# A change to a kernel

A Trainium2 kernel in raw Bass. Each change is traced through the code before it is run; then its result is given, and at the end why.

## The inputs

The reference program's inputs, by name, type and shape:

~~~text
x: float32 [2, 2048, 512]
condB_tauraws: float32 [2]
cond_256: float32 [2, 128]
condB_bn2: float32 [2]
cond_1024: float32 [2, 512]
itok_B_0_30: int32 [2]
itok_B_0_8: int32 [2]
itok_B_0_7: int32 [2]
L0_cond_tau_ctx: float32 []
L0_cond_Wg: float32 [512, 1024]
L0_cond_bg: float32 [512]
L0_cond_Wn1: float32 [128, 512]
L0_cond_bn1: float32 [128]
L0_cond_Wsoma: float32 [512, 512]
L0_cond_bsoma: float32 [512]
L0_cond_Wtemp: float32 [512, 512]
L0_cond_btemp: float32 [512]
L0_cond_Wout: float32 [512, 512]
L0_cond_gamma: float32 [512]
L0_cond_beta: float32 [512]
L1_cond_W: float32 [32, 512, 512]
L1_cond_b: float32 [32, 512]
L2_cond_W1: float32 [10, 512, 128]
L2_cond_b1: float32 [10, 128]
L2_cond_W2: float32 [10, 128, 512]
L2_cond_b2: float32 [10, 512]
L2_cond_gamma: float32 [10, 512]
L2_cond_beta: float32 [10, 512]
L3_cond_weight: float32 [8, 512, 512]
L3_cond_bias: float32 [8, 512]
~~~

## The kernel

This version passes the check below. Parts that the changes do not touch are left out, as marked.

~~~python
from contextlib import ExitStack
import concourse.bass as bass
from concourse import mybir
P = 128
BLK = 512
ALU = mybir.AluOpType
ACT = mybir.ActivationFunctionType
F32 = mybir.dt.float32
F32R = mybir.dt.float32r
I32 = mybir.dt.int32
U16 = mybir.dt.uint16
EPS = 1e-5
def after(engine, semaphore, count):
    if not isinstance(count, int) or count > 0:
        engine.wait_ge(semaphore, count)
def residual_chain_kernel(nc: bass.Bass, t: dict, out: bass.AP):
    B, SEQ, E = t["x"].shape
    NC = E // P
    NBLK = B * SEQ // BLK
    PER_SEQ = SEQ // BLK
    TILES = BLK // P
# ... lines 22 to 24 left out
    LAST = NBLK - 1
    BY_TOKEN = NBLK - 2
    assert NC == 4 and TILES == 4 and D == 2 and B == 2 and H == P and A == P and NBLK == 8
# ... lines 28 to 30 left out
    n_scratch = nc.dram_tensor("n_scratch", (NBLK, P, TILES, E), F32, kind="Internal").ap()
    xt_scratch = nc.dram_tensor("xt_scratch", (NBLK, P, NC, BLK), F32, kind="Internal").ap()
    mod_rows = nc.dram_tensor("mod_scratch", (D, BLK), F32, kind="Internal").ap()
    with ExitStack() as ctx:
# ... lines 35 to 48 left out
        x_pairs, x_planes = sb("x_pairs", [P, NC, BLK]), sb("x_planes", [P, NC, BLK])
# ... lines 50 to 66 left out
        cols = {n: col_all[:, a:a + s] for (n, _), a, s in zip(vectors, firsts, sizes)}
# ... lines 68 to 86 left out
        pt = [ctx.enter_context(nc.psum_tensor(f"pt{i}", [P, 512], F32)) for i in range(2)]
        pc = [ctx.enter_context(nc.psum_tensor(f"pc{i}", [P, 512], F32)) for i in range(2)]
        pm = [ctx.enter_context(nc.psum_tensor(f"pm{i}", [P, 512], F32)) for i in range(4)]
# ... lines 90 to 101 left out
        l1_in = [[sem(f"l1_in{b}{half}") for half in range(2)] for b in range(B)]
        l2_in, l3_in = ([sem(f"{n}{b}") for b in range(B)] for n in ("l2_in", "l3_in"))
        lw_in, b3_in = sem("lw_in"), sem("b3_in")
        yn_in, yx_in = sem("yn_in"), sem("yx_in")
# ... lines 106 to 125 left out
        (y_sum, y_lo, x2_lo, hid_lo, ln2_stats, ln2_mv, x3_sum, x3_lo, out_ready) = (
            sem(n) for n in ("y_sum", "y_lo", "x2_lo", "hid_lo", "ln2_stats", "ln2_mv", "x3_sum", "x3_lo",
                             "out_ready"))
        ln2_rstd, stats_seen = sem("ln2_rstd"), sem("stats_seen")
        l1_hi, l1_lo, l2_hi, l2_lo, l3_hi, l3_lo = (
            sem(n) for n in ("l1_hi", "l1_lo", "l2_hi", "l2_lo", "l3_hi", "l3_lo"))
        l1_eye, l3_eye, l3_turned, bias_done = (sem(n) for n in ("l1_eye", "l3_eye", "l3_turned", "bias_done"))
        def l1_w(b):
            return (wg_h[:, NC:2 * NC, :], wg_l[:, NC:2 * NC, :]) if b == 0 else (wo_h[:, :, :], wo_l[:, :, :])
# ... lines 135 to 142 left out
        l1_raw = [x_planes, stage_b]
        l2_raw = [mod[:, :, :], gate[:, :, :]]
        l3_raw = stage_b[:, :, :]
        def adapter_parts(b):
            return [(l2_raw[b][:, 0, :].rearrange("p (k a) -> p k a", k=NC),) + w1_w(b),
                    (l2_raw[b][:, 1, :],) + w2_w(b)]
        def n_tile(i, k):
            return (x_planes if isinstance(i, int) and i == 1 else x_pairs)[:, k, :]
# ... lines 151 to 162 left out
        def x3_of(j):
            return x_planes if turned_by_pe(j) else stage_b
        pairs16 = x_pairs[:, :, :].rearrange("p k q -> p (k q)").bitcast(U16).rearrange("p (g q) -> p g q", q=BLK)
        planes16 = x_planes[:, :, :].rearrange("p k q -> p (k q)").bitcast(U16).rearrange(
# ... lines 167 to 202 left out
        def turns_y(i):
            return BY_TOKEN <= i + 1 < NBLK
        def l3_bank(j, k):
            if turns_y(j + 2):
# ... lines 207 to 211 left out
        def _(sp):
            def load_weight(n):
                _, src, raw = L0W[n]
# ... lines 215 to 218 left out
                sp.dma_start(raw[:, :, :], src).then_inc(weight_in[n], 16)
# ... lines 220 to 222 left out
            def turn_x(i, ready, count):
                after(sp, ready, count)
                sp.dma_start(pairs16, x_halves[bass.ds(i * BLK, BLK), :], transpose=True).then_inc(x_turned, 16)
            def spread(done):
                for half in range(2):
                    for s in range(2):
                        sp.dma_start(planes16[64 * s:64 * s + 64, :, half, :],
                                     pairs16[half::2, s::2, :]).then_inc(done, 16)
            def spread_x(i, ready, count):
                sp.wait_ge(x_turned, i * 16)
                after(sp, ready, count)
# ... lines 234 to 260 left out
            for (_, src), a, s in zip(vectors, firsts, sizes):
# ... lines 262 to 283 left out
            which = [sp.value_load(idx[0:1, n:n + 1], min_val=0, max_val=m)
                     for n, m in enumerate([31, 31, 9, 9, 7, 7])]
# ... lines 286 to 293 left out
            def load_l1_half(b, half):
                src = t["L1_cond_W"][bass.ds(cat(b), 1)].rearrange("a (k p) o -> p (a k) o", p=P)
                part = slice(2 * half, 2 * half + 2)
                sp.dma_start(l1_raw[b][:, part, :], src[:, part, :]).then_inc(l1_in[b][half], 16)
            def load_l2(b):
                sp.dma_start(l2_raw[b][:, 0, :].rearrange("p (k a) -> p k a", k=NC),
                             t["L2_cond_W1"][bass.ds(lang(b), 1)].rearrange(
                                 "a (k p) h -> p (a k) h", p=P)).then_inc(l2_in[b], 16)
                sp.dma_start(l2_raw[b][:, 1, :], t["L2_cond_W2"][bass.ds(lang(b), 1)].rearrange(
                    "a p o -> (a p) o")).then_inc(l2_in[b], 16)
            def load_l3(b):
                sp.dma_start(l3_raw, t["L3_cond_weight"][bass.ds(subj(b), 1)].rearrange(
                    "a (k p) c -> p (a k) c", p=P)).then_inc(l3_in[b], 16)
            def load_b3(b):
                sp.dma_start(mod[:, b, :], t["L3_cond_bias"][bass.ds(subj(b), 1), :].rearrange(
                    "a c -> (a c)").partition_broadcast(P)).then_inc(b3_in, 16)
            def load_n_half(i, dest, half):
                part = slice(2 * half, 2 * half + 2)
                sp.dma_start(dest, block_of(n_scratch, i)[:, part, :]).then_inc(yn_in, 16)
            def load_xt_half(i, half):
# ... lines 314 to 320 stand in the diff
                sp.wait_ge(y_lo, i * NC)
                for half in range(2):
                    load_xt_half(i, half)
            def store_out(j, k):
                sp.wait_ge(out_ready, j * TILES + k + 1)
                sp.dma_start(tile_of(out_tiles, j, k), out_tile(j, k)).then_inc(out_done[k % 2], 16)
            def move_n2(j):
                sp.wait_ge(n2_squares, j * TILES)
                if j == 1:
                    sp.wait_ge(x3_lo, NC)
                else:
                    sp.wait_ge(n2_scaled, (j - 1) * NC)
                for q in range(4):
                    for a in range(4):
                        part, tok = slice(32 * a, 32 * a + 32), slice(P * a, P * a + P)
                        sp.dma_start(x_planes[32 * q:32 * q + 32, :, tok],
                                     squares_q[part, :, q, :]).then_inc(n2_in, 16)
            turn_n(LAST - 2)
            spread_n(LAST - 2)
            store_xt(LAST)
            with nc.allow_non_contiguous_dma(reason="bias columns, a few hundred words"):
                for b in range(B):
                    sp.dma_start(seq["b1"][:, b, :], cols_of(t["L1_cond_b"], cat(b))).then_inc(lw_in, 16)
                    sp.dma_start(seq["lb1"][:, b, 0:1], cols_of(t["L2_cond_b1"], lang(b))).then_inc(lw_in, 16)
                    for n, src in (("b2", "L2_cond_b2"), ("gamma2", "L2_cond_gamma"), ("beta2", "L2_cond_beta")):
                        sp.dma_start(seq[n][:, b, :], cols_of(t[src], lang(b))).then_inc(lw_in, 16)
            sp.wait_ge(n_spread, (LAST - 1) * 64)
            for half in range(2):
                load_n_half(0, x_pairs[:, 2 * half:2 * half + 2, :], half)
            store_n(LAST - 2)
            load_l1_half(0, 0)
            load_l1_half(0, 1)
# ... lines 353 to 362 stand in the diff
            store_n(LAST - 1)
            sp.wait_ge(temp_hi, NBLK * NC)
            sp.wait_ge(temp_lo, NBLK * NC)
            load_l3(0)
# ... lines 367 to 372 stand in the diff
            load_b3(1)
# ... lines 374 to 385 stand in the diff
            store_out(0, 0)
            load_y(3)
            store_out(0, 1)
            for i in range(2, NBLK):
                move_n2(i - 1)
                if i == 2:
                    load_y(4)
                    store_out(0, 2)
                    store_out(0, 3)
                    continue
                store_out(i - 2, 0)
                store_out(i - 2, 1)
                if i + 2 < NBLK:
                    load_y(i + 2)
                store_out(i - 2, 2)
# ... lines 401 to 404 left out
            for s in range(2):
                sp.wait_ge(out_done[s], 16 * 2 * NBLK)
        @block.gpsimd
        def _(pool):
# ... lines 409 to 417 left out
            for n, src in enumerate(("itok_B_0_30", "itok_B_0_8", "itok_B_0_7")):
                pool.dma_start(idx[0:1, 2 * n:2 * n + 2], t[src].rearrange("(a k) -> a k", a=1)).then_inc(idx_in, 16)
            eps, minus_half, minus_three, half = (const[:, q, :] for q in range(4))
            for c, value in ((eps, EPS), (minus_half, -0.5), (minus_three, -3.0), (half, 0.5)):
                nc.gpsimd.memset(c, value).then_inc(pool_step, 1)
            pool.wait_ge(pool_step, 5)
            def norm_scale(at, j, have_mv, done, between=None):
# ... lines 425 to 427 left out
                nc.gpsimd.tensor_tensor(nbias[:, :], mv[:, :, 0], half, ALU.mult).then_inc(pool_step, 1)
# ... lines 429 to 447 left out
            def norm2_scale(j):
                norm_scale(j * 8 + (5 + NBLK * 8), j, ln2_mv, ln2_rstd)
            def carry_context(i, k):
                pool.wait_ge(ctx_scan, i * NC + NC)
                nc.gpsimd.tensor_tensor(carry[:, 0, :], ctx_t[:, :, BLK - 1],
                                        keep[:, k:k + 1].to_broadcast([P, NC]),
                                        ALU.mult).then_inc(ctx_carry, 1)
            def carry_traces(i, m, k):
                pool.wait_ge(traces, i * (D * NC) + (m + 1) * D)
                nc.gpsimd.tensor_tensor(carry[:, 1:1 + D, m], stage_b[:, m % 2::2, BLK - 1],
                                        keep[:, k:k + 1].to_broadcast([P, D]),
                                        ALU.mult).then_inc(tr_carry, 1)
            def add_eye(chunks, first, eye):
                for q, chunk in enumerate(chunks):
                    o = slice((first + q) * P, (first + q + 1) * P)
                    nc.gpsimd.tensor_tensor(chunk[:, o], chunk[:, o], ident[:, :], ALU.add).then_inc(eye, 1)
            def l1_residual(b):
# ... lines 465 to 473 stand in the diff
            def step(i, first=False, ends=False, last=False):
                k = 0 if ends else 1
                carry_context(i, k)
# ... lines 477 to 486 stand in the diff
                    norm1_scale(i - 1, lambda: carry_traces(i, 2, k))
                carry_traces(i, 3, k)
            pool.wait_ge(setup_v, 4)
            step(0, first=True)
            with pool.Fori(1, PER_SEQ - 1) as i:
                step(i)
            step(PER_SEQ - 1, ends=True)
            with pool.Fori(PER_SEQ, LAST) as i:
                step(i)
            step(LAST, last=True)
# ... lines 497 to 516 stand in the diff
            def product(acc, pairs, start=True, stop=True):
                n = len(pairs)
                for q, (ah, al, bh, bl) in enumerate(pairs):
                    nc.tensor.matmul(acc, ah, bh, start=start and q == 0, stop=False)
                    nc.tensor.matmul(acc, ah, bl, start=False, stop=False)
                    last = nc.tensor.matmul(acc, al, bh, start=False, stop=stop and q == n - 1)
                return last
            def turn(acc, sources, stop=True):
                for q, src in enumerate(sources):
                    last = nc.tensor.matmul(acc[:, q * P:(q + 1) * P], src, ident[:, :], is_transpose=True,
                                            start=(q == 0), stop=stop and (q == 3), skip_group_check=True)
                return last
            def out_cols(m):
                return slice(m * P, (m + 1) * P)
            def prepare(n, chunks):
                pe.wait_ge(weight_in[n], 16)
                raw = L0W[n][2]
                for k in chunks:
# ... lines 535 to 538 left out
                    pieces = ([raw[:, 0, out_cols(q)] for q in range(4)] if n == WN1 else
                              [raw[:, q, out_cols(k)] for q in range(4)])
                    turn(pm[c % 4], pieces).then_inc(w_turned, 1)
            def prepare_behind(lists, m):
                for n, chunks in lists[m]:
                    prepare(n, chunks)
# ... lines 545 to 552 left out
            def of_x(wh, wl, at, o):
                return [(wh[:, at + c, o], wl[:, at + c, o], x_h[:, c, :], x_l[:, c, :]) for c in range(NC)]
            def first_products():
# ... lines 556 to 559 left out
                for q, (ah, al, bh, bl) in enumerate(pairs):
# ... lines 561 to 569 left out
                for q, (ah, al, bh, bl) in enumerate(pairs):
                    last = nc.tensor.matmul(pt[0][:, :], al, bh, start=False, stop=(q == NC - 1))
                last.then_inc(h1_mm, 1)
                pe.wait_ge(xcopy, TILES)
                for q, pair in enumerate(of_x(wg_h, wg_l, NC, out_cols(0))):
                    pe.wait_ge(w_hi, W_BEFORE[WGC] + q + 1)
                    pe.wait_ge(w_lo, W_BEFORE[WGC] + q + 1)
                    last = product(u_bank[0][:, :], [pair], start=(q == 0), stop=(q == NC - 1))
                last.then_inc(u_mm, 1)
# ... lines 579 to 610 left out
            def temp_product(j, chunks):
                for c in chunks:
                    pe.wait_ge(temp_hi, j * NC + (c + 1))
                    pe.wait_ge(temp_lo, j * NC + (c + 1))
                    for m in range(NC):
# ... lines 616 to 620 left out
                        last = nc.tensor.matmul(pm[m][:, :], wt_l[:, c, o], t_h[:, c, :], start=False,
                                                stop=(c == NC - 1))
                        if c == NC - 1:
                            last.then_inc(wt_mm, 1)
            def out_product(j, k):
                tok = out_cols(k)
                for c in range(NC):
# ... lines 628 to 630 left out
                    last = product(pm[k][:, :], [(s_h[:, c, tok], s_l[:, c, tok], wo_h[:, c, :], wo_l[:, c, :])],
                                   start=(c == 0), stop=(c == NC - 1))
                last.then_inc(wo_mm, 1)
# ... lines 634 to 684 left out
            with pe.Fori(2, NBLK) as i:
# ... lines 686 to 692 left out
            def turn_y(i, c):
                if c == 0:
                    pe.wait_ge(yn_in, i * 32 + 32)
                    pe.wait_ge(out_ready, (i - 3) * TILES)
                if c >= 2:
                    pe.wait_ge(y_sum, i * NC + (c - 1))
                turn(pt[c % 2], [n_tile(i, k)[:, out_cols(c)] for k in range(TILES)]).then_inc(ty_done, 1)
            def l1_product(i, b, m):
# ... lines 701 to 709 left out
                wh, wl = l1_w(b)
                product(l1_bank(i, m)[:, :], of_x(wh, wl, 0, out_cols(m))).then_inc(l1_mm, 1)
            def w1_product(i, b):
                pe.wait_ge(l2_hi, b * 2 + 2)
                pe.wait_ge(l2_lo, b * 2 + 2)
                pe.wait_ge(x2_hi, i * NC + NC - 1)
                pe.wait_ge(x2_lo, i * NC + NC - 1)
                wh, wl = w1_w(b)
                c_h, c_l = x2_parts_of(i)
                pairs = [(wh[:, c, :], wl[:, c, :], c_h[:, c, :], c_l[:, c, :]) for c in range(NC)]
# ... lines 720 to 724 left out
            def xx_product(i, b, k):
# ... lines 726 to 730 left out
                if k < 3 and i >= 2 and turns_y(i):
                    pe.wait_ge(out_ready, (i - 2) * TILES + k + 1)
                tok = out_cols(k)
                turn(pm[k], [x2_of(i)[:, c, tok] for c in range(NC)], stop=False)
                wh, wl = w2_w(b)
                hh, hl = h_h[:, tok], h_l[:, tok]
                nc.tensor.matmul(pm[k][:, :], hh, wh, start=False, stop=False, skip_group_check=True)
                nc.tensor.matmul(pm[k][:, :], hl, wh, start=False, stop=False, skip_group_check=True)
                nc.tensor.matmul(pm[k][:, :], hh, wl, start=False, stop=True,
                                 skip_group_check=True).then_inc(xx_mm, 1)
            def turn_n2(j):
                pe.wait_ge(n2_act, n2_acts(j))
                pe.wait_ge(n2_dve, 2 if j == 0 else 4)
                for c in range(NC):
                    turn(n2_bank(j, c), [stage_a[:, k, out_cols(c)] for k in range(TILES)]).then_inc(tn_done, 1)
            def l3_tile(j, k):
                b = j // PER_SEQ
                if turns_y(j + 2) and k < 3:
                    pe.wait_ge(n2_act, n2_acts(j + 1))
                elif turns_y(j + 2):
                    pe.wait_ge(y_sum, (j + 3) * NC + 3)
# ... lines 752 to 757 stand in the diff
                wh, wl = l3_w(b)
                ch, cl = x3_parts_of(j)
                for c in range(NC):
                    if k == 0:
                        pe.wait_ge(x3_hi, j * NC + c + 1)
                        pe.wait_ge(x3_lo, j * NC + c + 1)
                    last = product(l3_bank(j, k)[:, :], [(ch[:, c, tok], cl[:, c, tok], wh[:, c, :], wl[:, c, :])],
                                   start=(c == 0), stop=(c == NC - 1))
                last.then_inc(l3_mm, 1)
            def first_step2():
                for m in range(1, NC):
                    l1_product(1, 0, m)
                turn_n2(0)
                w1_product(1, 0)
                pe.wait_ge(l3_hi, NC)
                pe.wait_ge(l3_lo, NC)
# ... lines 774 to 793 left out
            def step2(i):
                b = i // PER_SEQ
                l1_product(i, b, 0)
                l1_product(i, b, 1)
                if turns_y(i):
# ... lines 799 to 802 left out
                if turns_y(i):
# ... lines 804 to 812 left out
            def last_blocks():
# ... lines 814 to 818 left out
                wh, wl = l3_w(1)
                for c in range(NC):
                    pe.wait_ge(x3_hi, LAST * NC + c + 1)
                    pe.wait_ge(x3_lo, LAST * NC + c + 1)
                    for k in range(TILES):
                        if c == 0:
                            pe.wait_ge(out_ready, (LAST - 1) * TILES + k + 1)
                        tok, bank = out_cols(k), l3_bank(LAST, k)
                        nc.tensor.matmul(bank[:, :], t_h[:, c, tok], wh[:, c, :], start=(c == 0), stop=False)
                        nc.tensor.matmul(bank[:, :], t_h[:, c, tok], wl[:, c, :], start=False, stop=False)
                        last = nc.tensor.matmul(bank[:, :], t_l[:, c, tok], wh[:, c, :], start=False,
                                                stop=(c == NC - 1))
                        if c == NC - 1:
                            last.then_inc(l3_mm, 1)
            temp_product(LAST, range(NC))
            pe.wait_ge(l1_hi, NC)
            pe.wait_ge(l1_lo, NC)
            pe.wait_ge(soma_g, NBLK * NC)
# ... lines 837 to 856 left out
            pe.wait_ge(l1_hi, 2 * NC)
            pe.wait_ge(l1_lo, 2 * NC)
            for i in range(PER_SEQ, NBLK):
# ... lines 860 to 862 left out
        def _(act):
            def prepare(n, chunks):
                for k in chunks:
                    c = W_BEFORE[n] + k
                    hi, _ = w_dest(n, k)
                    act.wait_ge(w_turned, c + 1)
                    nc.scalar.activation(hi, pm[c % 4][:, :], ACT.Identity, scale=W_SCALE[n]).then_inc(w_hi, 1)
            def prepare_behind(lists, m):
                for n, chunks in lists[m]:
                    prepare(n, chunks)
# ... lines 873 to 951 left out
            def linear_hi(b, chunks):
                for k in chunks:
                    act.wait_ge(l1_eye, b * NC + k + 1)
                    nc.scalar.activation(l1_w(b)[0][:, k, :], l1_raw[b][:, k, :], ACT.Identity).then_inc(l1_hi, 1)
            def traces_part(i, last=False):
                z_tanh(i, 0)
                z_tanh(i, 1)
                if last:
                    act.wait_ge(u_mm, NBLK * NC)
# ... lines 961 to 964 left out
                if not last:
# ... lines 966 to 968 left out
                if not last:
                    weave_x(i + 1, 2)
                soma_gelu(i, 0)
                if not last:
# ... lines 973 to 980 left out
                if not last:
                    for c in range(NC):
                        x_hi_part(i + 1, c)
            def step(i, last=False):
# ... lines 985 to 992 left out
                traces_part(i, last)
# ... lines 994 to 1037 left out
            with act.Fori(2, LAST) as i:
                step(i)
            step(LAST, last=True)
            def adapter_hi(b):
                act.wait_ge(l2_in[b], 32)
                for raw, wh, _ in adapter_parts(b):
                    nc.scalar.activation(wh, raw, ACT.Identity).then_inc(l2_hi, 1)
# ... lines 1045 to 1047 left out
            def y_hi_part(i, c):
                act.wait_ge(y_sum, i * NC + (c + 1))
                if c == 0:
                    after(act, l1_mm, i * NC)
                nc.scalar.activation(x_h[:, c, :], ctx_t[:, c, :], ACT.Identity,
                                     bias=cols["beta"][:, c:c + 1]).then_inc(y_hi, 1)
            def x2_parts(i, m):
                b = i // PER_SEQ
                act.wait_ge(l1_mm, i * NC + (m + 1))
                after(act, w1_mm, i)
                nc.scalar.activation(x2_parts_of(i)[0][:, m, :], l1_bank(i, m)[:, :], ACT.Identity,
                                     bias=seq["b1"][:, b, m:m + 1])
                if i >= 2:
                    act.wait_ge(xx_mm, (i - 1) * TILES)
                    act.wait_ge(x3_sum, (i - 1) * NC)
                nc.scalar.activation(x2_of(i)[:, m, :], l1_bank(i, m)[:, :], ACT.Identity,
                                     bias=seq["b1b2"][:, b, m:m + 1]).then_inc(x2_hi, 1)
            def x3_hi_part(j, m):
                if j == LAST - 1:
                    act.wait_ge(w1_mm, NBLK)
# ... lines 1068 to 1070 left out
                bias = {"bias": seq["beta_b2"][:, j // PER_SEQ, m:m + 1]} if turned_by_pe(j) else {}
                nc.scalar.activation(x3_parts_of(j)[0][:, m, :], x3_of(j)[:, m, :], ACT.Identity,
                                     **bias).then_inc(x3_hi, 1)
            def scale_n2(j, m):
                b = j // PER_SEQ
                act.wait_ge(n2_in, j * 256)
                nc.scalar.activation(stage_b[:, m, :].rearrange("p (k a i) -> p k a i", k=TILES, a=4),
                                     x_planes[:, m, :].rearrange("p (a k i) -> p k a i", k=TILES, a=4), ACT.Identity,
                                     bias=seq["beta_b2"][:, b, m:m + 1],
                                     scale=seq["gamma2"][:, b, m:m + 1]).then_inc(n2_scaled, 1)
            def relu_part(i):
                act.wait_ge(w1_mm, i + 1)
                after(act, hid_lo, i)
                nc.scalar.activation(h1[:, :], l1_bank(i, 0)[:, :], ACT.Relu,
                                     bias=seq["lb1"][:, i // PER_SEQ, 0:1]).then_inc(relu_done, 1)
                act.wait_ge(relu_done, i + 1)
                after(act, xx_mm, i * TILES)
                nc.scalar.activation(h_h[:, :], h1[:, :], ACT.Identity).then_inc(hid_hi, 1)
            def normalise(j, k):
                act.wait_ge(ln2_rstd, j + 1)
                if j == 1:
                    act.wait_ge(tn_done, NC)
                elif j >= 2:
                    act.wait_ge(n2_squares, (j - 1) * TILES)
                nc.scalar.activation(stage_a[:, k, :], pm[k][:, :], ACT.Identity, bias=nbias[:, k:k + 1],
                                     scale=rstd[:, k:k + 1]).then_inc(n2_act, 1)
            def step2(i):
# ... lines 1098 to 1119 stand in the diff
            for c in range(NC):
                y_hi_part(0, c)
            gates(LAST)
            act.wait_ge(bias_done, 1)
            x2_parts(0, 0)
            x2_parts(0, 1)
            subject_hi(0, 0, pt[0])
            subject_hi(0, 1, pt[1])
            adapter_hi(0)
            x2_parts(0, 2)
            x2_parts(0, 3)
            for c in range(NC):
                y_hi_part(1, c)
            subject_hi(0, 2, pt[0])
            subject_hi(0, 3, pt[1])
            relu_part(0)
            for k in range(TILES):
                normalise1(LAST, k)
            linear_hi(1, range(NC))
            x2_parts(1, 0)
            x2_parts(1, 1)
            act.wait_ge(n_out, 16 * NBLK)
            normalise(0, 0)
            normalise(0, 1)
            x2_parts(1, 2)
            x2_parts(1, 3)
            for m in range(NC):
                x3_hi_part(0, m)
            relu_part(1)
            for c in range(NC):
# ... lines 1150 to 1155 stand in the diff
                x3_hi_part(LAST - 1, m)
            normalise(LAST, 0)
            normalise(LAST, 1)
            for m in range(NC):
                x3_hi_part(LAST, m)
        @block.vector
        def _(dve):
            def f32(ap):
                return ap.bitcast(F32)
            def prepare(n, chunks):
                for k in chunks:
                    c = W_BEFORE[n] + k
                    hi, lo = w_dest(n, k)
                    dve.wait_ge(w_hi, c + 1)
                    nc.vector.scalar_tensor_tensor(lo, pm[c % 4][:, :], W_SCALE[n], f32(hi), ALU.mult,
                                                   ALU.subtract).then_inc(w_lo, 1)
            def prepare_behind(lists, m):
                for n, chunks in lists[m]:
                    prepare(n, chunks)
            def x_lo_part(k):
                tok = slice(k * P, (k + 1) * P)
                dve.wait_ge(xcopy, k + 1)
                nc.vector.tensor_tensor(x_l[:, :, tok], x_t[:, :, tok], f32(x_h[:, :, tok]),
                                        ALU.subtract).then_inc(xlo, 1)
            def x_lo_chunk(i, c):
                dve.wait_ge(xcopy, i * NC + (c + 1))
                nc.vector.tensor_tensor(x_l[:, c, :], x_t[:, c, :], f32(x_h[:, c, :]), ALU.subtract).then_inc(xlo, 1)
# ... lines 1183 to 1188 left out
            def hidden_lo(i):
                dve.wait_ge(h1_hi, i + 1)
                after(dve, mod_mm, i)
                nc.vector.tensor_tensor(h_l[:, :], h1[:, :], f32(h_h[:, :]), ALU.subtract).then_inc(h1_lo, 1)
# ... lines 1193 to 1197 left out
            def gated_soma_lo(j, m):
                after(dve, wo_mm, j * TILES)
                dve.wait_ge(s_hi, j * NC + (m + 1))
                nc.vector.tensor_tensor(s_l[:, m, :], gate[:, m % 2, :], f32(s_h[:, m, :]),
                                        ALU.subtract).then_inc(s_lo, 1)
# ... lines 1203 to 1223 left out
            def modulate(i, m):
# ... lines 1225 to 1228 left out
                for d, tr in enumerate((tr0, tr1)):
                    nc.vector.scalar_tensor_tensor(tr[:, m % 2, :], mod[:, d, :], w_blend[:, d, m:m + 1],
                                                   ctx_t[:, m, :], ALU.mult, ALU.mult).then_inc(prods, 1)
            def scan_traces(i, m):
                for d, tr in enumerate((tr0, tr1)):
# ... lines 1234 to 1242 left out
            def temporal_lo(i, m):
                after(dve, wt_mm, i * NC)
                dve.wait_ge(temp_hi, i * NC + (m + 1))
                nc.vector.tensor_tensor(t_l[:, m, :], tr0[:, m % 2, :], f32(t_h[:, m, :]),
                                        ALU.subtract).then_inc(temp_lo, 1)
            def norm_stats(j, k):
                dve.wait_ge(wo_mm, j * TILES + (k + 1))
                nc.vector.bn_stats(stats[:, k, :], pm[k][:, :]).then_inc(ln_stats, 1)
                dve.wait_ge(ln_stats, j * TILES + (k + 1))
                dve.sem_inc(stats_seen, 1)
                nc.vector.bn_aggr(mv[:, k, :], stats[:, k, :]).then_inc(ln_mv, 1)
            def y_sum_part(i, c, turned=False):
                if c == 0:
                    dve.wait_ge(yx_in, i * 32 + 32)
                if turned:
                    dve.wait_ge(ty_done, i * NC + (c + 1 - BY_TOKEN * NC))
                elif c == 0:
                    dve.wait_ge(yn_in, i * 32 + 32)
# ... lines 1261 to 1266 stand in the diff
                modulate(i, 0)
                gate_sum(i, 1)
                scan_traces(i, 0)
                gate_sum(i, 2)
                gate_x(i, 1)
                modulate(i, 1)
                blend_traces(i, 0)
                gate_sum(i, 3)
                scan_traces(i, 1)
                temporal_lo(i, 0)
                norm_stats(i - 1, 0)
                gate_x(i, 2)
                modulate(i, 2)
                blend_traces(i, 1)
                norm_stats(i - 1, 1)
                norm_stats(i - 1, 2)
                norm_stats(i - 1, 3)
                scan_traces(i, 2)
                temporal_lo(i, 1)
                gate_x(i, 3)
                modulate(i, 3)
                blend_traces(i, 2)
                scan_traces(i, 3)
                temporal_lo(i, 2)
                if last:
# ... lines 1292 to 1297 stand in the diff
                        x_lo_chunk(i + 1, c)
            def step(i, last=False):
                gates(i - 1, lambda: hidden_lo(i))
                for c in range(NC):
                    scan_context(i, c)
                traces_part(i, last)
            nc.vector.memset(keep[:, :], 1.0).then_inc(setup_v, 1)
            nc.vector.memset(carry[:, :, :], 0.0).then_inc(setup_v, 1)
            nc.vector.memset(col_two[:, :], 2.0).then_inc(setup_v, 1)
            dve.wait_ge(setup_v, 3)
            nc.vector.memset(keep[:, 0:1], 0.0).then_inc(setup_v, 1)
            for k in range(TILES):
                x_lo_part(k)
            prepare(WN1, [0])
            prepare(WGC, range(NC))
            hidden_lo(0)
            dve.wait_ge(rows_copied, 1)
            dve.wait_ge(wide_in, 16 * 3)
            for d in range(D):
                nc.vector.tensor_tensor(dblend[:, d, :], blend[:, d, :], blend[:, 1 - d, :],
                                        ALU.subtract).then_inc(setup_v, 1)
# ... lines 1319 to 1328 left out
            nc.vector.tensor_tensor(wn2_l[:, :], col_wn2[:, :], f32(wn2_h[:, :]), ALU.subtract).then_inc(consts_v, 1)
# ... lines 1330 to 1370 left out
            with dve.Fori(2, LAST) as i:
                step(i)
            step(LAST, last=True)
            def biases():
                dve.wait_ge(lw_in, 16 * 5 * B)
                nc.vector.tensor_tensor(seq["b1b2"][:, :, :], seq["b1"][:, :, :], seq["b2"][:, :, :], ALU.add)
                nc.vector.tensor_tensor(seq["beta_b2"][:, :, :], seq["beta2"][:, :, :], seq["b2"][:, :, :],
                                        ALU.subtract).then_inc(bias_done, 1)
            def subject_lo(b, k, bank):
                dve.wait_ge(l3_hi, b * NC + k + 1)
                wh, wl = l3_w(b)
                nc.vector.tensor_tensor(wl[:, k, :], bank[:, :], f32(wh[:, k, :]),
                                        ALU.subtract).then_inc(l3_lo, 1)
            def y_lo_part(i, c):
                dve.wait_ge(y_hi, i * NC + (c + 1))
                nc.vector.scalar_tensor_tensor(x_l[:, c, :], ctx_t[:, c, :], cols["beta"][:, c:c + 1],
                                               f32(x_h[:, c, :]), ALU.add, ALU.subtract).then_inc(y_lo, 1)
            def x2_lo_part(i, m):
                after(dve, w1_mm, i)
                dve.wait_ge(x2_hi, i * NC + (m + 1))
                c_h, c_l = x2_parts_of(i)
                nc.vector.scalar_tensor_tensor(c_l[:, m, :], l1_bank(i, m)[:, :], seq["b1"][:, i // PER_SEQ, m:m + 1],
                                               f32(c_h[:, m, :]), ALU.add, ALU.subtract).then_inc(x2_lo, 1)
            def x3_sum_part(j, m):
                dve.wait_ge(x2_hi, j * NC + (m + 1))
                if turned_by_pe(j):
                    dve.wait_ge(tn_done, (0 if j == 0 else NC) + (m + 1))
                    after(dve, n2_scaled, 0 if j == 0 else (LAST - 1) * NC)
                    nc.vector.scalar_tensor_tensor(x_planes[:, m, :], n2_bank(j, m)[:, :],
                                                   seq["gamma2"][:, j // PER_SEQ, m:m + 1], x2_of(j)[:, m, :],
                                                   ALU.mult, ALU.add).then_inc(x3_sum, 1)
                else:
                    dve.wait_ge(n2_scaled, (j - 1) * NC + (m + 1))
                    nc.vector.tensor_tensor(stage_b[:, m, :], stage_b[:, m, :], x2_of(j)[:, m, :],
                                            ALU.add).then_inc(x3_sum, 1)
            def x3_lo_part(j, m):
                if j != LAST - 1:
                    after(dve, l3_mm, (min(j, LAST - 1)) * TILES)
                dve.wait_ge(x3_hi, j * NC + (m + 1))
                c_h, c_l = x3_parts_of(j)
                if turned_by_pe(j):
                    nc.vector.scalar_tensor_tensor(c_l[:, m, :], x_planes[:, m, :],
                                                   seq["beta_b2"][:, j // PER_SEQ, m:m + 1],
                                                   f32(c_h[:, m, :]), ALU.add, ALU.subtract).then_inc(x3_lo, 1)
                else:
                    nc.vector.tensor_tensor(c_l[:, m, :], stage_b[:, m, :], f32(c_h[:, m, :]),
                                            ALU.subtract).then_inc(x3_lo, 1)
            def hid_lo_part(i):
                dve.wait_ge(hid_hi, i + 1)
                nc.vector.tensor_tensor(h_l[:, :], h1[:, :], f32(h_h[:, :]), ALU.subtract).then_inc(hid_lo, 1)
            def output(j, k):
# ... lines 1422 to 1424 left out
                nc.vector.tensor_tensor(out_tile(j, k), l3_bank(j, k)[:, :], mod[:, j // PER_SEQ, :],
                                        ALU.add).then_inc(out_ready, 1)
            def norm2_stats(i, k):
                dve.wait_ge(xx_mm, i * TILES + (k + 1))
                nc.vector.bn_stats(stats[:, k, :], pm[k][:, :]).then_inc(ln2_stats, 1)
                dve.wait_ge(ln2_stats, i * TILES + (k + 1))
                dve.sem_inc(stats_seen, 1)
                nc.vector.bn_aggr(mv[:, k, :], stats[:, k, :]).then_inc(ln2_mv, 1)
            def normalise(j, k):
                dve.wait_ge(ln2_rstd, j + 1)
                after(dve, n2_squares, 0 if j == 0 else (LAST - 1) * TILES)
                nc.vector.tensor_scalar(stage_a[:, k, :], pm[k][:, :], rstd[:, k:k + 1], nbias[:, k:k + 1],
                                        ALU.mult, ALU.add).then_inc(n2_dve, 1)
            def turn_squares(j, k):
                dve.wait_ge(n2_act, n2_acts(j - 1) + k + 1)
                if j == 1:
                    dve.wait_ge(l3_turned, 2 * NC)
                else:
# ... lines 1443 to 1496 stand in the diff
            x2_lo_part(0, 1)
            subject_lo(0, 0, pt[0])
# ... lines 1499 to 1507 stand in the diff
            x2_lo_part(0, 3)
            for c in range(NC):
                y_lo_part(1, c)
            subject_lo(0, 2, pt[0])
# ... lines 1512 to 1518 stand in the diff
            dve.wait_ge(n_out, 16 * NBLK)
            dve.wait_ge(b3_in, 16 * B)
            x2_lo_part(1, 1)
            normalise(0, 2)
            normalise(0, 3)
            x2_lo_part(1, 2)
            x3_sum_part(0, 0)
            x3_sum_part(0, 1)
            x2_lo_part(1, 3)
            x3_lo_part(0, 0)
            x3_lo_part(0, 1)
            x3_sum_part(0, 2)
            x3_sum_part(0, 3)
# ... lines 1532 to 1553 stand in the diff
            normalise(LAST, 3)
            output(LAST - 1, 0)
            output(LAST - 1, 1)
            x3_sum_part(LAST, 0)
            x3_sum_part(LAST, 1)
            x3_lo_part(LAST, 0)
            x3_sum_part(LAST, 2)
            x3_lo_part(LAST, 1)
            x3_sum_part(LAST, 3)
            x3_lo_part(LAST, 2)
            x3_lo_part(LAST, 3)
            output(LAST - 1, 2)
            output(LAST - 1, 3)
            for k in range(TILES):
                output(LAST, k)
_INS = ['x', 'condB_tauraws', 'cond_256', 'condB_bn2', 'cond_1024', 'itok_B_0_30', 'itok_B_0_8', 'itok_B_0_7',
# ... lines 1570 to 1591 left out
~~~

## The check

Each version is built for the chip and then run in the instruction-level simulator with its race detector on. The run must end, and the outputs must be finite and agree with the reference within bounds. A version can fail by a data race, a semaphore race, a deadlock, NaN or inf, wrong values, a read of memory that it has not written, or a refusal by the build. The simulator fills memory that was never written with NaN and refuses most reads of bytes that still belong to an earlier tile. The race detector takes semaphore waits and drains, with what follows from them, as order. Queue order serves between TensorE's matmuls and transposes, except in the row-tile case below; on another engine it does not order a compute instruction's write after an earlier compute instruction's read, whatever the distance. It also counts as data races, when nothing orders them, two engines on one PSUM bank and 32-partition quadrant, reads included; two matmuls from different row tiles of one tiling mode into one bank and quadrant; and two Pool instructions in which different Q7 cores both read or both write the same 16 partitions, the cores being counted from each operand's start partition. A wait on an engine's compute instruction covers its earlier compute instructions. Most reads of SBUF or PSUM bytes last written under another tensor's name are refused, padding included.

## Change 1, to the kernel above

~~~diff
--- before.py
+++ after.py
@@ -314,7 +314,7 @@
                 part = slice(2 * half, 2 * half + 2)
                 sp.dma_start(ctx_t[:, part, :], block_of(xt_scratch, i)[:, part, :]).then_inc(yx_in, 16)
             def load_y(i):
-                sp.wait_ge(y_sum, i * NC)
+                sp.wait_ge(y_sum, i * NC if i != 2 else NC)
                 sp.wait_ge(n_out, i * 16 + 16)
                 for half in range(2):
                     load_n_half(i, x_pairs[:, 2 * half:2 * half + 2, :], half)
@@ -353,10 +353,6 @@
             sp.wait_ge(xt_out, NBLK * 16)
             sp.wait_ge(prods, (LAST * NC + 2) * D)
             load_xt_half(0, 0)
-            sp.wait_ge(l1_hi, NC)
-            sp.wait_ge(l1_lo, NC)
-            for half in range(2):
-                load_n_half(1, x_planes[:, 2 * half:2 * half + 2, :], half)
             sp.wait_ge(prods, (LAST * NC + 4) * D)
             load_xt_half(0, 1)
             load_l2(0)
@@ -367,6 +363,10 @@
             sp.wait_ge(y_lo, NC)
             load_xt_half(1, 0)
             load_xt_half(1, 1)
+            sp.wait_ge(l1_hi, NC)
+            sp.wait_ge(l1_lo, NC)
+            for half in range(2):
+                load_n_half(1, x_planes[:, 2 * half:2 * half + 2, :], half)
             sp.wait_ge(l2_hi, 2)
             sp.wait_ge(l2_lo, 2)
             load_b3(0)
@@ -374,12 +374,12 @@
             sp.wait_ge(l3_turned, NC)
             load_l1_half(1, 0)
             load_l1_half(1, 1)
+            load_y(2)
             store_n(LAST)
             def second_l3():
                 sp.wait_ge(l1_hi, 2 * NC)
                 sp.wait_ge(l1_lo, 2 * NC)
                 load_l3(1)
-            load_y(2)
             second_l3()
             sp.wait_ge(s_lo, NBLK * NC)
             load_l2(1)
@@ -465,9 +465,9 @@
                 for half in range(2):
                     pool.wait_ge(l1_in[b][half], 16)
                     add_eye([l1_raw[b][:, 2 * half + q, :] for q in range(2)], 2 * half, l1_eye)
-            def linear_lo(b, chunks=range(NC)):
+            def linear_lo(b):
                 wh, wl = l1_w(b)
-                for k in chunks:
+                for k in range(NC):
                     pool.wait_ge(l1_hi, b * NC + k + 1)
                     nc.gpsimd.tensor_tensor(wl[:, k, :], l1_raw[b][:, k, :], wh[:, k, :].bitcast(F32),
                                             ALU.subtract).then_inc(l1_lo, 1)
@@ -477,10 +477,7 @@
                 carry_traces(i, 0, k)
                 if last:
                     l1_residual(0)
-                    linear_lo(0, (0, 1))
                 carry_traces(i, 1, k)
-                if last:
-                    linear_lo(0, (2, 3))
                 if first:
                     carry_traces(i, 2, k)
                 else:
@@ -497,20 +494,13 @@
             def l3_residual(b):
                 pool.wait_ge(l3_in[b], 16)
                 add_eye([l3_raw[:, q, :] for q in range(NC)], 0, l3_eye)
-            def adapter_lo(b):
-                for n, (raw, wh, wl) in enumerate(adapter_parts(b)):
-                    pool.wait_ge(l2_hi, b * 2 + n + 1)
-                    nc.gpsimd.tensor_tensor(wl, raw, wh.bitcast(F32), ALU.subtract).then_inc(l2_lo, 1)
             l3_residual(0)
             norm1_scale(LAST)
             l1_residual(1)
             norm2_scale(0)
             linear_lo(1)
             l3_residual(1)
-            with pool.Fori(1, PER_SEQ) as j:
-                norm2_scale(j)
-            adapter_lo(1)
-            with pool.Fori(PER_SEQ, NBLK) as j:
+            with pool.Fori(1, NBLK) as j:
                 norm2_scale(j)
         @block.tensor
         def _(pe):
@@ -752,6 +742,8 @@
                 elif j == LAST - 1 and k >= 2:
                     pe.wait_ge(n2_act, n2_acts(LAST))
                     pe.wait_ge(n2_dve, 4)
+                elif j == LAST - 1 and k == 0:
+                    pe.wait_ge(out_ready, j * TILES - 1)
                 else:
                     after(pe, out_ready, j * TILES + max(k - 1, 0))
                 tok = out_cols(k)
@@ -1098,22 +1090,17 @@
                 if i >= 3:
                     for m in range(NC):
                         x3_hi_part(i - 2, m)
+                x2_parts(i, 0)
                 normalise(i - 1, 0)
+                x2_parts(i, 1)
                 normalise(i - 1, 1)
-                x2_parts(i, 0)
                 normalise(i - 1, 2)
+                x2_parts(i, 2)
                 normalise(i - 1, 3)
-                x2_parts(i, 1)
-                if i == PER_SEQ - 1:
-                    adapter_hi(1)
-                x2_parts(i, 2)
-                if i < LAST:
-                    y_hi_part(i + 1, 0)
-                    y_hi_part(i + 1, 1)
                 x2_parts(i, 3)
                 if i < LAST:
-                    y_hi_part(i + 1, 2)
-                    y_hi_part(i + 1, 3)
+                    for c in range(NC):
+                        y_hi_part(i + 1, c)
                 relu_part(i)
                 for m in range(NC):
                     scale_n2(i - 1, m)
@@ -1150,6 +1137,7 @@
                 y_hi_part(2, c)
             for k in range(NC):
                 subject_hi(1, k, pc[k % 2])
+            adapter_hi(1)
             for i in range(2, NBLK):
                 step2(i)
             for m in range(NC):
@@ -1261,6 +1249,12 @@
                 n = pt[c % 2][:, :] if turned else n_tile(i, c)
                 nc.vector.scalar_tensor_tensor(ctx_t[:, c, :], n, cols["gamma"][:, c:c + 1],
                                                ctx_t[:, c, :], ALU.mult, ALU.add).then_inc(y_sum, 1)
+            def first_linear_lo(chunks):
+                for k in chunks:
+                    dve.wait_ge(l1_hi, k + 1)
+                    wh, wl = l1_w(0)
+                    nc.vector.tensor_tensor(wl[:, k, :], l1_raw[0][:, k, :], f32(wh[:, k, :]),
+                                            ALU.subtract).then_inc(l1_lo, 1)
             def traces_part(i, last=False):
                 gate_sum(i, 0)
                 gate_x(i, 0)
@@ -1292,6 +1286,8 @@
                     y_sum_part(0, 0)
                     y_sum_part(0, 1)
                 blend_traces(i, 3)
+                if last:
+                    first_linear_lo((0, 1))
                 temporal_lo(i, 3)
                 if not last:
                     for c in range(NC):
@@ -1443,54 +1439,60 @@
                     dve.wait_ge(x3_lo, j * NC)
                 nc.vector.transpose(squares[:, :, k, :], stage_a[:, k, :].rearrange("p (f i) -> p f i", i=32)
                                     ).then_inc(n2_squares, 1)
+            def adapter_lo(b):
+                for n, (raw, wh, wl) in enumerate(adapter_parts(b)):
+                    dve.wait_ge(l2_hi, b * 2 + n + 1)
+                    nc.vector.tensor_tensor(wl, raw, f32(wh), ALU.subtract).then_inc(l2_lo, 1)
             def step2(i):
                 j = i - 2
+                y_sums = [] if i == LAST else [lambda c=c: y_sum_part(i + 1, c, turns_y(i)) for c in range(NC)]
+                def y_next(count):
+                    for _ in range(count):
+                        if y_sums:
+                            y_sums.pop(0)()
                 if j >= 1:
                     for m in range(NC):
                         x3_lo_part(j, m)
+                x2_lo_part(i, 0)
                 turn_squares(i - 1, 0)
+                if not turns_y(i):
+                    y_next(1)
+                x2_lo_part(i, 1)
+                y_next(2)
                 turn_squares(i - 1, 1)
-                x2_lo_part(i, 0)
                 turn_squares(i - 1, 2)
+                x2_lo_part(i, 2)
                 turn_squares(i - 1, 3)
-                x2_lo_part(i, 1)
+                if not turns_y(i):
+                    y_next(1)
+                x2_lo_part(i, 3)
+                y_next(2)
                 if i < LAST:
-                    y_sum_part(i + 1, 0, turns_y(i))
-                    y_sum_part(i + 1, 1, turns_y(i))
-                x2_lo_part(i, 2)
-                if i < LAST and not turns_y(i):
-                    y_sum_part(i + 1, 2)
-                    y_sum_part(i + 1, 3)
-                x2_lo_part(i, 3)
-                if i < LAST and turns_y(i):
-                    y_sum_part(i + 1, 2, True)
-                    y_sum_part(i + 1, 3, True)
-                if i < LAST:
-                    y_lo_part(i + 1, 0)
-                    y_lo_part(i + 1, 1)
+                    for c in range(NC):
+                        y_lo_part(i + 1, c)
                 output(j, 2 if j == 0 else 0)
-                if i < LAST:
-                    y_lo_part(i + 1, 2)
-                    y_lo_part(i + 1, 3)
                 hid_lo_part(i)
-                x3_sum_part(i - 1, 0)
-                x3_sum_part(i - 1, 1)
                 output(j, 3 if j == 0 else 1)
-                x3_sum_part(i - 1, 2)
-                x3_sum_part(i - 1, 3)
                 if i == LAST:
                     for m in range(NC):
-                        x3_lo_part(LAST - 1, m)
+                        x3_sum_part(i - 1, m)
                 if j > 0:
                     output(j, 2)
                 for k in range(TILES):
                     norm2_stats(i, k)
+                if i < LAST:
+                    for m in range(NC):
+                        x3_sum_part(i - 1, m)
+                else:
+                    for m in range(NC):
+                        x3_lo_part(i - 1, m)
                 if j > 0:
                     output(j, 3)
             y_sum_part(0, 2)
             y_sum_part(0, 3)
             for c in range(NC):
                 y_lo_part(0, c)
+            first_linear_lo((2, 3))
             biases()
             gates(LAST)
             x2_lo_part(0, 0)
@@ -1499,9 +1501,7 @@
             subject_lo(0, 1, pt[1])
             norm_stats(LAST, 0)
             norm_stats(LAST, 1)
-            for n, (raw, wh, wl) in enumerate(adapter_parts(0)):
-                dve.wait_ge(l2_hi, n + 1)
-                nc.vector.tensor_tensor(wl, raw, f32(wh), ALU.subtract).then_inc(l2_lo, 1)
+            adapter_lo(0)
             for c in range(NC):
                 y_sum_part(1, c)
             x2_lo_part(0, 2)
@@ -1512,7 +1512,10 @@
             subject_lo(0, 3, pt[1])
             norm_stats(LAST, 2)
             norm_stats(LAST, 3)
+            for c in range(3):
+                y_sum_part(2, c)
             hid_lo_part(0)
+            y_sum_part(2, 3)
             for k in range(TILES):
                 norm2_stats(0, k)
             x2_lo_part(1, 0)
@@ -1532,22 +1535,17 @@
             x3_lo_part(0, 2)
             x3_lo_part(0, 3)
             hid_lo_part(1)
-            y_sum_part(2, 0)
-            y_sum_part(2, 1)
+            for c in range(NC):
+                y_lo_part(2, c)
             output(0, 0)
-            y_sum_part(2, 2)
-            y_sum_part(2, 3)
-            y_lo_part(2, 0)
-            y_lo_part(2, 1)
             output(0, 1)
             subject_lo(1, 0, pc[0])
             subject_lo(1, 1, pc[1])
-            y_lo_part(2, 2)
-            y_lo_part(2, 3)
             for k in range(TILES):
                 norm2_stats(1, k)
             subject_lo(1, 2, pc[0])
             subject_lo(1, 3, pc[1])
+            adapter_lo(1)
             for i in range(2, NBLK):
                 step2(i)
             normalise(LAST, 2)
~~~

### Trace

1. Hunks in order.
- `load_y`: for i=2 the `y_sum` wait drops from 8 to 4.
- SP: the block 1 load into `x_planes` moves behind `load_xt_half(1, *)`; `load_y(2)` moves before `store_n(LAST)`.
- Pool: `linear_lo(0)` and `adapter_lo(1)` go; the `norm2_scale` loops merge.
- PE: `l3_tile(LAST-1, 0)` waits `out_ready` 23 instead of 24.
- ScalarE `step2`: `x2_parts` and `normalise` interleave differently; `adapter_hi(1)` moves before the loop.
- VectorE: adds `first_linear_lo` and `adapter_lo`; moves `y_sum_part(2, *)` earlier, reorders `step2`, and moves `x3_sum` and `x3_lo(6)` relative to `norm2_stats`.

2. `load_y(2)` writes `x_pairs`, because `n_tile(2, k)` is `x_pairs` and only i==1 uses `x_planes`. Its last readers are `y_sum_part(0, 0..3)`, which bring `y_sum` to 4. Waiting for 4 therefore releases exactly this buffer. The `ctx_t` half still follows `sp.wait_ge(y_lo, i * NC)` = 8, so block 1's `ctx_t` readers have finished.

3. Can `yn_in` be confused? VectorE waits for 64 for block 1. Formerly `y_sum >= 8` kept block 2's two increments out until that wait had passed. Now SP passes on `l2_hi`, `l2_lo`, `l3_turned >= 4`, `y_sum >= 4` and `n_out >= 48`. Whether `l3_turned >= 4` implies `y_sum(1)` lies in omitted PE lines. The Trainium skill's DMA page warns that two in-flight DMAs sharing a semaphore can fill each other's count. On the chip this is a real suspicion.

4. The unmodified order gives a test of how the checker treats that pattern. There, block 0 is loaded (+32), then `load_xt_half(0, 0)`, then block 1 (+32), then `load_xt_half(0, 1)`. `y_sum_part(0, 0)` needs `yx_in >= 32`, so it cannot pass until SP has issued block 1. Its `yn_in >= 32` wait thus meets four increments of 16, with no intervening observer in the printed SP lines. That version passes, so increments from one SP queue appear to be accepted in issue order. The new block 1 and 2 overlap has the same form. The change removes the old overlap for block 0, because block 1 now follows `y_lo >= 4`. Some risk remains.

5. `first_linear_lo((0, 1))` precedes `temporal_lo(LAST, 3)` and waits for `l1_hi` 1 and 2. Could ScalarE need that `temp_lo` first? In the passing code Pool ran `linear_lo(0, (0, 1))` before `carry_traces(LAST, 1)`, and chunks 2 and 3 before `carry_traces(LAST, 2)`. `blend_traces(LAST, 1)` and `blend_traces(LAST, 2)` wait for those carries, ahead of temporal chunks 1 and 2. Hence all four `l1_hi` increments are available without `temporal_lo(LAST, 3)`. No cycle results.

6. The new operands of `first_linear_lo` are in SBUF, on VectorE: `x_planes`, `wg_h`, `wg_l`, all legal. The `l1_hi` wait carries ScalarE's order after `l1_eye` and the `u_mm` wait in its final trace part. SP waits for `l1_hi` and `l1_lo` 4 before overwriting `x_planes`. Pool's later `l1_lo` increments need `l1_hi >= 5`; ScalarE reaches `linear_hi(1)` only after `relu_part(0)`, which needs PE past its own `l1_lo >= 4`. The mixed producers do not overlap.

7. Early `y_sum_part(2, 0..3)` waits `yx_in` 96 and `yn_in` 96. SP's prerequisites are subject turns fed by earlier VectorE work, and `y_lo >= 8` from `y_lo_part(1, *)`, also earlier. `store_n(LAST)` no longer stands in front, and `norm_stats(LAST, 2)` and `(LAST, 3)` precede the sums. No return path runs through `hid_lo_part(0)`. `y_lo_part(2, *)` follows ScalarE's `y_hi`, whose first chunk waits `l1_mm >= 8`, protecting `x_h` and `x_l`.

8. `adapter_hi(1)` waits 32 on `l2_in[1]`; SP issues both loads after `s_lo` 32. Is the `w1_w(1)` or `w2_w(1)` destination free? Its definition is omitted. Formerly `adapter_hi(1)` wrote its high halves at i=3, before `w1_product(3, 0)`, so those cannot be batch 0's live adapter storage. No printed line shows a buffer becoming free only between i=2 and i=3. `adapter_lo(1)` follows its `l2_hi` waits, and PE needs 4 of each. Nothing printed contradicts it.

9. `step2` by hand, i=2: `x2_parts(2, 0)` needs `x3_sum >= 4`, finished before the loop. VectorE performs sums 1+2+1 for block 3, four in total. At i=3, `load_y(4)` was issued during SP's iteration i=2. At i=5, turned sums run as 2+2, after `x2_lo(1)` and `x2_lo(3)`, the same relative order as before. At i=7 the list is empty. `turn_squares(i-1, k)` follows a matching `normalise(i-1, k)` without needing a later `x2_lo`.

10. `x3_sum(i-1)` now follows `norm2_stats(i)` for i<7. The next `x2_parts(i+1)` needs `x3_sum >= i*4`, which this supplies. For i=5 and 6, `xx_product` needs `out_ready` up to 4(i-2)+3; outputs 0, 1 and 2 all precede the statistics. PE's omitted waits cannot be fully checked.

11. At i=7, `x3_lo(6)` follows `norm2_stats(7)`. Would `xx_product(7)` wait behind `l3_tile(6)`? The old `l3_tile(6, 0)` needed `out_ready` 24, whose `output(5, 3)` itself followed those statistics, so xx(7) must come earlier on PE. The new wait for 23 covers `output(5, 2)`. It drops only `output(5, 3)`, and tile 1 still waits for 24. This matches alternating banks, though `l3_bank`'s default lines are omitted.

12. Forecast: no certain failure is found. The riskiest new access is block 2's load beside block 1's. Its data is closed by `y_sum >= NC`, and its shared count resembles the accepted block 0 overlap. A semaphore race is the leading alternative, followed by a cycle in omitted PE lines.

Verdict before the run: it passes the check (chance of passing: 74 in 100).

### Result

The version failed with a semaphore race.

~~~text
SemaphoreRace: SP (I-380) increments semaphore 131:yn_in from 64 to 80 and is not ordered after DVE (I-5296)'s wait for it >= 64, which can be met by SP (I-353) (incremented it to 48), SP (I-354) (incremented it to 64) and also by SP (I-354) (incremented it to 64) and this update: on hardware the wait may pass after either.
~~~

## Trying a fix

Step 3's suspicion was right, and step 4's analogy with block 0 did not settle it. The DVE wait for `yn_in` 64 is in `y_sum_part(1, 0)`. SP I-353 and I-354 are block 1's two loads, which bring the count to 48 and 64; I-380 is block 2's first load, from 64 to 80. The change lowered the `y_sum` wait of `load_y(2)` from 8 to `NC`. Four increments all come from `y_sum_part(0, *)`, so they free `x_pairs` but order nothing after the DVE wait or block 1's increments. Block 2's 16 can then stand in for a missing part of block 1. A repair must order block 2's load after either. A fifth `y_sum` increment comes only from `y_sum_part(1, 0)`, past that wait, and needs only one constant. Blocks 3 and later keep `i * NC`, which covers this already.

~~~diff
--- before.py
+++ after.py
@@ -315,5 +315,5 @@
                 sp.dma_start(ctx_t[:, part, :], block_of(xt_scratch, i)[:, part, :]).then_inc(yx_in, 16)
             def load_y(i):
-                sp.wait_ge(y_sum, i * NC if i != 2 else NC)
+                sp.wait_ge(y_sum, i * NC if i != 2 else NC + 1)
                 sp.wait_ge(n_out, i * 16 + 16)
                 for half in range(2):
~~~

`y_sum` 5 follows the DVE wait for `yn_in` 64, so both of block 2's increments come after it. A new cycle is unlikely: block 1's loads are issued before `load_y(2)`, and the old code waited there for all eight sums. Block 2's load into `x_pairs` still comes before `store_n(LAST)` and before the remaining block 1 sums are required. The remaining risk is a second fault, hidden by this one, in the reordered `step2` or in left-out PE waits. Chance of passing: 82 in 100.

The patched version passed the check.

The run confirms that waiting for `NC + 1` removes the race and adds no cycle; the patched version was not run on a chip. The patch cures the fault. It gives up only block 2's load ahead of block 1's first sum. "A repair must order" is too strong: a separate semaphore for block 2's loads would also do. SP could instead wait for `yn_in` 64 before those loads.

## Why change 1 failed

The deciding rule is that of the check's semaphore races: an increment which a wait does not count is safe if ordered after that wait or after the increments it counted. Before the change `y_sum` 8 gave the first order. A chip could be harmed: the Trainium skill's page on DMA bandwidth and descriptors says that two in-flight DMAs sharing a semaphore can let a wait pass over stale data.

The trace in hindsight. Step 3 had the fault: it noted that `y_sum >= 8` had kept block 2's increments out until the 64 wait passed. Step 4 then dismissed it by inferring that "increments from one SP queue appear to be accepted in issue order". The result refutes that rule, and the skill page cited in step 3 already said the opposite.

Step 4's claim that the block 1 and 2 overlap "has the same form" is also false, and so is its remark that the printed SP lines show "no intervening observer" in the old order. In the passing kernel SP waited for `l1_hi` and `l1_lo` between the loads of blocks 0 and 1. Those counts follow `l1_in`, raised by the `load_l1_half(0, *)` DMAs that SP issued after block 0's loads. Such completions, whose strongly ordered increments follow earlier writes of the same engines, are the likely reason that the overlap passed. After the change SP issues `load_l1_half(1, *)` behind block 1's loads, but no printed SP line waits for what follows from them before block 2's load.

The printed VectorE order decides the rest. `y_sum_part(0, 3)`, `y_lo_part(0, c)` and `adapter_lo(0)` all precede `y_sum_part(1, c)`, so `y_sum` 4, `y_lo` 4 and `l2_lo` 2 prove nothing about the 64 wait. Step 3 left `l3_turned >= 4` open, since its PE lines are left out; the reported race shows that it gives neither order.

Step 2 established that `x_pairs` was free, and step 12 treated that as closing the data side. The unproved part was the arrival of block 1's data in `x_planes`. Naming a semaphore race as the leading alternative was sound.

To carry over. When a DMA load is issued earlier on a semaphore shared with the previous load, check that its release follows the consumer's wait for that previous load, or the increments that the wait counts; a free destination buffer is not enough.
